# Macaron block: two gated half feed-forwards around causal multi-head attention

A Trainium2 kernel in raw Bass, and a series of changes to it. Each change is traced through the code, then its result is given.

Each batch row runs a gated feed-forward with token shift, causal attention over 16 heads in 8 pairs, and a second gated feed-forward. `C` is 256 and the 2048 tokens go in four chunks of 512, or sixteen blocks of 128, with the residual kept in `x_sb`. TensorE does transposes and matmuls into the PSUM tensors `pa` to `pd`. ScalarE evacuates them with activations, VectorE does normalisation, mixing and adds, GpSimd does powers, masks and scaling, and the sync engine moves data. Every engine runs its own stream, and counted semaphores order them; some counts are raised once at the start so that first waits pass.

## The inputs

The reference program's inputs, by name, type and shape:

~~~text
L0_attn_x: float32 [2, 2048, 256]
L0_attn_Wq: float32 [256, 256]
L0_attn_bq: float32 [256]
L0_attn_Wk: float32 [256, 1024]
L0_attn_bk: float32 [1024]
L0_attn_Wv: float32 [256, 1024]
L0_attn_bv: float32 [1024]
L0_attn_Wo: float32 [1024, 256]
L0_attn_bo: float32 [256]
L0_attn_Wc: float32 [16, 64]
L0_ffn_W_r: float32 [256, 256]
L0_ffn_W_k: float32 [256, 256]
L0_ffn_W_v: float32 [256, 256]
L0_ffn_mu_r: float32 [256]
L0_ffn_mu_k: float32 [256]
~~~

## The kernel

This version passes the check below. Parts that the changes do not touch are left out, as marked.

~~~python
import concourse.bass as bass
from concourse import mybir
from contextlib import ExitStack
def macaron_block(nc, x, out, ffn_wr, ffn_wk, ffn_wv, mu_r, mu_k, wq, bq, wk_t, bk, wc_t, wv, bv, wo, bo,
                  qk_scratch, shift_scratch, den_scratch, rden_scratch):
    fp32, bf16, i32 = mybir.dt.float32, mybir.dt.bfloat16, mybir.dt.int32
    ALU, ACT, AX = mybir.AluOpType, mybir.ActivationFunctionType, mybir.AxisListType
    P = 128
    C = wq.shape[2]
    BATCH = qk_scratch.shape[0]
    T = x.shape[0] // BATCH
    KT = C // P
    CH = 512
    NCH = T // CH
    BPC = CH // P
    NBLK = T // P
    HEADS, LAT = 16, 64
    HD = C // HEADS
    PAIRS = HEADS // 2
    PRODUCTS = ((0, 0), (0, 1), (0, 2), (1, 0), (1, 1), (2, 0))
    QROWS = len(PRODUCTS) * HD + 1
    SCALE = LAT ** -0.5
    EPS = 1e-5
    SAFE = 35.0 / SCALE
    MARGIN = 1.01
    MASKED = -3.0e38
    UNITS = []
# ... lines 28 to 30 left out
    NU = len(UNITS)
    FIRST = [u for u in range(NU) if u == 0 or UNITS[u - 1][0] != UNITS[u][0]]
    LAST = [u for u in range(NU) if u == NU - 1 or UNITS[u + 1][0] != UNITS[u][0]]
    DIAG = [sum(UNITS[v][3] for v in range(u)) for u in range(NU)]
    NDIAG = NCH * BPC
    NP_BUF = 4
    PV_LAG = 3
    GROUPS = NCH // 2
    assert NU % NP_BUF == 0 and NU % 2 == 0
    ctx = ExitStack()
    with ctx:
        def sb(name, shape, dt=fp32):
            return ctx.enter_context(nc.sbuf_tensor(name, shape, dt))
        def sem(name):
            return ctx.enter_context(nc.semaphore(name))
# ... lines 46 to 73 left out
        def view(t, k, n, shape):
            flat = t[:].rearrange("p a b -> p (a b)")[:, 2 * k:2 * (k + n)].bitcast(fp32)
            return flat.rearrange("p (a b) -> p a b", a=shape[0])
        W = CH * KT
# ... lines 78 to 96 left out
        pa, pb, pc, pd = (ctx.enter_context(nc.psum_tensor(n, [P, 2, CH], fp32)) for n in ("pa", "pb", "pc", "pd"))
# ... lines 98 to 101 left out
        consts_set, ident_set, kc_done, kc_copied = sem("consts_set"), sem("ident_set"), sem("kc_done"), sem("kc_copied")
        x_loaded = [sem(f"x_loaded{c}") for c in range(NCH)]
        out_stored = [sem(f"out_stored{c}") for c in range(NCH)]
        dve_step, waited = sem("dve_step"), sem("waited")
        stats_ready, rstd_ready, xn_ready = sem("stats_ready"), sem("rstd_ready"), sem("xn_ready")
        pool_step = sem("pool_step")
        xnt_made, xnt_copied = sem("xnt_made"), sem("xnt_copied")
        mixed = sem("mixed")
        gate_made, gate_ready = sem("gate_made"), sem("gate_ready")
        k_made, k_relu, kact_ready = sem("k_made"), sem("k_relu"), sem("kact_ready")
        ffn_made, ffn_read, ffn_added = sem("ffn_made"), sem("ffn_read"), sem("ffn_added")
        q_made, kp_made, v_made = sem("q_made"), sem("kp_made"), sem("v_made")
        q_copied, kp_copied, squares = sem("q_copied"), sem("kp_copied"), sem("squares")
        v_stored, q_split, k_split = sem("v_stored"), sem("q_split"), sem("k_split")
        q_saved, k_saved = sem("q_saved"), sem("k_saved")
        norms_made, norms_read = sem("norms_made"), sem("norms_read")
        bound_inputs, bound_ready, shift_ready, shift_saved = (
            sem("bound_inputs"), sem("bound_ready"), sem("shift_ready"), sem("shift_saved"))
        over_ready, over_counted, flag_ready = sem("over_ready"), sem("over_counted"), sem("flag_ready")
        pair_loaded = [sem(f"pair_loaded{i}") for i in range(2)]
        ones_rows = sem("ones_rows")
        scored, exped, masked, summed, valued = sem("scored"), sem("exped"), sem("masked"), sem("summed"), sem("valued")
        y_copied, den_made, den_copied = sem("y_copied"), sem("den_made"), sem("den_copied")
        den_sent, den_back, rden_made, rden_sent, rden_back = (
            sem("den_sent"), sem("den_back"), sem("rden_made"), sem("rden_sent"), sem("rden_back"))
        y_scaled, bo_added, o_made, o_added = sem("y_scaled"), sem("bo_added"), sem("o_made"), sem("o_added")
        g_loaded, g_scored, g_read, g_max, g_sent, g_step = (
            sem("g_loaded"), sem("g_scored"), sem("g_read"), sem("g_max"), sem("g_sent"), sem("g_step"))
        LN_TURNS, FFN_TURNS = 3 * NCH, 2 * NCH
        V_TILES = NBLK * HEADS * LAT // CH
        def ln(b, st, c):
            return b * LN_TURNS + (st * NCH + c)
        def ff(b, w, c):
            return b * FFN_TURNS + (w * NCH + c)
        def the_pair_before(pp):
            return nc.s_assert_within(pp * 2 - 1, 0, PAIRS - 1,
                                      skip_runtime_bounds_check_because="the first turn is left out")
        def wait_alone(eng, s, count):
            eng.wait_ge(s, count)
            eng.sem_inc(waited, 1)
        G_TURNS, G_STEPS = 2 * NBLK, 4
# ... lines 143 to 146 left out
        def g_turn(b, p, i):
            return (b * PAIRS + p) * G_TURNS + i
        O_BANKS = 6
        LOADS = 16 * (2 * len(PRODUCTS) + 2)
        block = ctx.enter_context(nc.Block())
        @block.sync
        def _(sp):
            for s, n in ((q_saved, 16), (k_saved, 16), (g_sent, 16), (den_sent, 48)):
                sp.sem_inc(s, n)
            def load_x0(c):
                rows = x[c * CH:(c + 1) * CH, :].rearrange("(n p) c -> p n c", p=P)
                sp.dma_start(x_sb[:, c * BPC:(c + 1) * BPC, :], rows).then_inc(x_loaded[c], 16)
            load_x0(0)
            sp.dma_start(wk_raw, wk_t).then_inc(wk_loaded, 16)
            sp.dma_start(b_k_raw[:], bk).then_inc(wk_loaded, 16)
            sp.wait_ge(wc_zeroed, 1)
            for i in range(2):
                sp.dma_start(wc_pair[i * LAT:(i + 1) * LAT, i * HD:(i + 1) * HD], wc_t).then_inc(wc_loaded, 16)
            for dst, src in ((mur, mu_r), (muk, mu_k), (w_r, ffn_wr), (w_k, ffn_wk), (w_v, ffn_wv)):
                sp.dma_start(dst[:], src).then_inc(w_loaded, 16)
            for c in range(1, NCH):
                load_x0(c)
            for dst, src in ((w_q, wq), (b_q, bq), (w_val, wv), (w_o, wo)):
                sp.dma_start(dst[:], src).then_inc(attn_w_loaded, 16)
            sp.dma_start(b_val[:], bv.to_broadcast([P, HEADS * LAT])).then_inc(attn_w_loaded, 16)
            sp.dma_start(b_o[:], bo.to_broadcast([P, C])).then_inc(attn_w_loaded, 16)
            def part_rows(b, p, what, part):
                src = qk_scratch[b, what, part, bass.ds(p * (2 * HD), 2 * HD), :]
                return src.rearrange("(h d) t -> d h t", h=2)
            def load_pair(b, p, par):
                for s, (qp, kp) in enumerate(PRODUCTS):
                    rows = slice(s * HD, (s + 1) * HD)
                    sp.dma_start(qs[par][rows, :, :], part_rows(b, p, 0, qp)).then_inc(pair_loaded[par], 16)
                    sp.dma_start(ks[par][rows, :, :], part_rows(b, p, 1, kp)).then_inc(pair_loaded[par], 16)
                src = shift_scratch[b, bass.ds(p * 2, 2), :].rearrange("(o h) t -> o h t", o=1)
                sp.dma_start(qs[par][QROWS - 1:QROWS, :, :], src).then_inc(pair_loaded[par], 16)
                sp.dma_start(vb[par][:].rearrange("p a b -> p (a b)"),
                             slots[:, bass.ds(p, 1), :].rearrange("p o n -> p (o n)")).then_inc(pair_loaded[par], 16)
            def reciprocals(n):
# ... lines 186 to 194 left out
                for h in range(2):
                    src = rden_scratch.rearrange("g (c h) n -> h (g c) n", h=2)[h:h + 1]
                    sp.dma_start(rden[h * LAT:(h + 1) * LAT, :, :],
                                 src.to_broadcast([LAT, NCH, CH])).then_inc(rden_back, 16)
            def load_x(row, c):
                rows = x[bass.ds(row * T + c * CH, CH), :].rearrange("(n p) c -> p n c", p=P)
                sp.dma_start(x_sb[:, c * BPC:(c + 1) * BPC, :], rows).then_inc(x_loaded[c], 16)
            with sp.Fori(0, BATCH) as b:
                for c in range(NCH):
                    for what, parts, split, saved in ((0, q_parts, q_split, q_saved), (1, k_parts, k_split, k_saved)):
                        sp.wait_ge(split, b * NCH + (c + 1))
                        dst = qk_scratch[b, what, :, :, c * CH:(c + 1) * CH].rearrange("s (f p) t -> p (s f) t", p=P)
                        sp.dma_start(dst, parts.rearrange("p s f t -> p (s f) t")).then_inc(saved, 16)
                sp.wait_ge(shift_ready, b + 1)
                sp.dma_start(shift_scratch[b], shift).then_inc(shift_saved, 16)
# ... lines 210 to 215 left out
                with sp.If(general > 0):
                    with sp.Fori(0, PAIRS) as p:
# ... lines 218 to 223 left out
                        with nc.allow_non_contiguous_dma(reason="a column of maxima becomes a row"):
                            sp.dma_start(dst, g_shift[:]).then_inc(g_sent, 16)
                        wait_alone(sp, g_sent, (b * PAIRS + p) * 16 + 32)
                with sp.Else():
# ... lines 228 to 242 left out
                for c in range(NCH):
                    sp.wait_ge(ffn_added, ff(b, 1, c) + 1)
                    rows = out[bass.ds(b * T + c * CH, CH), :].rearrange("(n p) c -> p n c", p=P)
                    sp.dma_start(rows, x_sb[:, c * BPC:(c + 1) * BPC, :]).then_inc(out_stored[c], 16)
# ... lines 247 to 253 left out
        def _(pe):
            mm = nc.tensor.matmul
            def transposes(b, st, c):
                pe.wait_ge(xn_ready, ln(b, st, c) + 1)
                pe.wait_ge(xnt_copied, ln(b, st, c) + 1)
                for ft in range(KT):
                    for i in range(BPC):
                        last = nc.tensor.transpose(pa[:, ft, i * P:(i + 1) * P], xn[c % 2][:, i, ft * P:(ft + 1) * P],
                                                   ident[:])
                last.then_inc(xnt_made, 1)
            def ffn(b, w):
                for c in range(NCH):
                    if w == 1 and c == NCH - 1:
                        with pe.If(b < BATCH - 1):
                            transposes(b + 1, 0, 0)
                    pe.wait_ge(mixed, ff(b, w, c) + 1 + 1)
                    pe.wait_ge(gate_ready, ff(b, w, c) + 1)
                    if w == 1 and c == 0:
                        pe.wait_ge(o_added, b * NBLK + NBLK)
                    for i in range(BPC):
                        for kt in range(KT):
                            last = mm(pc[:, i // 2, (i % 2) * C:(i % 2 + 1) * C], x_r[c % 2][:, kt, i * P:(i + 1) * P],
                                      w_r[:, kt, :], start=kt == 0, stop=kt == KT - 1)
                    last.then_inc(gate_made, 1)
                    pe.wait_ge(k_relu, ff(b, w, c) + 1)
                    for mt in range(KT):
                        for kt in range(KT):
                            last = mm(pb[:, mt, :], w_k[:, kt, mt * P:(mt + 1) * P], x_k[c % 2][:, kt, :],
                                      start=kt == 0, stop=kt == KT - 1)
                    last.then_inc(k_made, 1)
                    if c + 2 < NCH:
                        transposes(b, 2 * w, c + 2)
                    elif w == 0:
                        transposes(b, 1, c + 2 - NCH)
                    elif c == NCH - 1:
                        with pe.If(b < BATCH - 1):
                            transposes(b + 1, 0, 1)
                    pe.wait_ge(kact_ready, ff(b, w, c) + 1)
                    pe.wait_ge(ffn_read, ff(b, w, c) + 1)
                    for i in range(BPC):
                        for kt in range(KT):
                            last = mm(pd[:, i // 2, (i % 2) * C:(i % 2 + 1) * C], kact[c % 2][:, kt, i * P:(i + 1) * P],
                                      w_v[:, kt, :], start=kt == 0, stop=kt == KT - 1)
                    last.then_inc(ffn_made, 1)
            def value_tile(b, half, c, i):
                tile = half * NBLK + c * BPC + i
                if tile >= 2:
                    pe.wait_ge(v_stored, b * V_TILES + (tile - 1))
                for kt in range(KT):
                    last = mm(pd[:, tile % 2, :], xt[c][:, kt, i * P:(i + 1) * P],
                              w_val[:, kt, half * CH:(half + 1) * CH], start=kt == 0, stop=kt == KT - 1)
                last.then_inc(v_made, 1)
            def projections(b):
                for c in range(NCH):
                    turn = b * NCH + c
                    pe.wait_ge(xnt_copied, ln(b, 1, c) + 1 + 1)
                    if c == 0:
                        pe.wait_ge(k_relu, ff(b, 0, NCH - 1) + 1 + 1)
                        pe.wait_ge(gate_ready, ff(b, 0, NCH - 1) + 1 + 1)
                    else:
                        pe.wait_ge(norms_read, turn)
                    for what, (dst, wt, made) in enumerate(((pb, w_q, q_made), (pc, w_kc, kp_made))):
                        if dst is pc and c > 0:
                            pe.wait_ge(kp_copied, turn)
                        for mt in range(KT):
                            for kt in range(KT):
                                last = mm(dst[:, mt, :], wt[:, kt, mt * P:(mt + 1) * P], xt[c][:, kt, :],
                                          start=kt == 0, stop=kt == KT - 1)
                        last.then_inc(made, 1)
                        if c == 0 and what == 0:
                            pe.wait_ge(ffn_read, ff(b, 0, NCH - 1) + 1 + 1)
                        for i in range(2):
                            value_tile(b, 0, c, 2 * what + i)
                    if c + 2 < NCH:
                        transposes(b, 1, c + 2)
                    pe.wait_ge(squares, turn * 2 + 2)
                    for what in range(2):
                        for ft in range(KT):
                            last = mm(pb[0:HEADS, what, :], head_rows[:, ft, :], sq[what][:, ft, :],
                                      start=ft == 0, stop=ft == KT - 1)
                    last.then_inc(norms_made, 1)
                for c in range(NCH):
                    for i in range(BPC):
                        value_tile(b, 1, c, i)
                    if c == 0:
                        pe.wait_ge(over_ready, b + 1)
                        wait_alone(pe, norms_read, (b + 1) * NCH)
                        mm(pb[0:1, 0, 0:1], over[:], ones[0:HEADS, 0:1], start=True, stop=True)\
                            .then_inc(over_counted, 1)
            def score(n, par, u):
                c, j, off, _ = UNITS[u]
                pe.wait_ge(exped, n * NU + (u + 1))
                for h in range(2):
                    last = mm(scores[u % 2][:, h, off:], ks[par][0:QROWS, h, j * P:(j + 1) * P],
                              qs[par][0:QROWS, h, c * CH + off:(c + 1) * CH], start=True, stop=True)
                last.then_inc(scored, 1)
            def value(n, par, u):
                c, j, off, diag = UNITS[u]
                if u in FIRST:
                    pe.wait_ge(y_copied, n * NCH + (c + 1))
                if diag:
                    pe.wait_ge(masked, n * NDIAG + (DIAG[u] + 1))
                else:
                    pe.wait_ge(exped, n * NU + (u + 2 + 1))
                for h in range(2):
                    last = mm(pc[h * LAT:(h + 1) * LAT, c % 2, off:], vb[par][:, j, h * LAT:(h + 1) * LAT],
                              probs[u % NP_BUF][:, h, off:], start=u in FIRST, stop=u in LAST)
                last.then_inc(valued, 1)
            def denominators(n, g):
                last_unit = LAST[2 * g + 1]
                pe.wait_ge(summed, n * NU + (last_unit + NP_BUF + 1))
                pe.wait_ge(den_copied, n * GROUPS + (g + 1))
                for r in range(4):
                    last = mm(pd[32 * r:32 * (r + 1), g, :], ones[:], acc[2 * g + r // 2][:, r % 2, :],
                              start=True, stop=True)
                last.then_inc(den_made, 1)
            pe.wait_ge(ident_set, 1)
            pe.sem_inc(valued, NP_BUF)
            pe.sem_inc(den_made, GROUPS)
            transposes(0, 0, 0)
            pe.wait_ge(wk_loaded, 32)
            pe.wait_ge(wc_loaded, 32)
            for p in range(PAIRS):
                for ct in range(KT):
                    mm(pc[:, ct, p * 2 * HD:(p + 1) * 2 * HD], wk_raw[:, p, ct * P:(ct + 1) * P], wc_pair[:],
                       start=True, stop=True)
            per = P // (2 * HD)
            for p in range(PAIRS):
                r = p % per
                last = mm(pb[32 * r:32 * (r + 1), 0, p // per:p // per + 1], wc_pair[:], b_k_raw[:, p:p + 1],
                          start=True, stop=True)
            last.then_inc(kc_done, 1)
            pe.wait_ge(w_loaded, 16 * 5)
            pe.wait_ge(consts_set, 3)
            transposes(0, 0, 1)
            pe.wait_ge(kc_copied, 2)
            with pe.Fori(0, BATCH) as b:
                ffn(b, 0)
                pe.wait_ge(attn_w_loaded, 16 * 6)
                projections(b)
                wait_alone(pe, flag_ready, b + 1)
                general = pe.value_load(flag[0:1, 0:1], min_val=0, max_val=HEADS)
                with pe.If(general > 0):
                    with pe.Fori(0, PAIRS) as p:
                        loads = len(PRODUCTS) * 32
                        wait_alone(pe, g_loaded, (b * PAIRS + p) * loads + loads)
                        for i in range(G_TURNS):
                            h, blk = divmod(i, NBLK)
                            pe.wait_ge(g_read, g_turn(b, p, i) + 1)
                            for k in range(blk // BPC + 1):
# ... lines 404 to 408 left out
                with pe.Else():
                    pe.sem_inc(g_scored, PAIRS * G_TURNS)
                wait_alone(pe, ones_rows, b * 2 + 2)
                def arrived(n_half, par):
                    pe.wait_ge(pair_loaded[par], n_half * LOADS + LOADS)
# ... lines 414 to 443 left out
                for first in range(0, NBLK, O_BANKS):
                    blks = range(first, min(first + O_BANKS, NBLK))
                    for p in range(PAIRS):
                        if first == 0:
                            pe.wait_ge(y_scaled, b * PAIRS + (p + 1) + 1)
                        for blk in blks:
                            if p == 0 and first > 0:
                                pe.wait_ge(o_added, b * NBLK + (blk - O_BANKS + 1))
                            last = mm(banks[2 + blk % O_BANKS][:, 0:C], slots[:, p, blk * P:(blk + 1) * P],
                                      w_o[:, p, :], start=p == 0, stop=p == PAIRS - 1)
# ... lines 454 to 459 left out
        def _(act):
            A = nc.scalar.activation
            def copy_xnt(b, st, c):
                act.wait_ge(xnt_made, ln(b, st, c) + 1)
                act.wait_ge(mixed, ff(b, st // 2, c) + 1 if st != 1 else ff(b, 1, 0) + 1)
                dst = xt[c] if st == 1 else xnt[c % 2][:, :, 1:CH + 1]
                A(dst, pa[:], ACT.Copy).then_inc(xnt_copied, 1)
            def ffn(b, w):
                for c in range(NCH):
                    if w == 1 and c == NCH - 1:
                        with act.If(b < BATCH - 1):
                            copy_xnt(b + 1, 0, 0)
                    act.wait_ge(gate_made, ff(b, w, c) + 1)
                    if c >= 2:
                        act.wait_ge(ffn_read, ff(b, w, c - 1) + 1)
                    A(gate[c % 2].rearrange("p (a b) c -> p a (b c)", a=2), pc[:], ACT.Sigmoid).then_inc(gate_ready, 1)
                    act.wait_ge(k_made, ff(b, w, c) + 1)
                    if c >= 2:
                        act.wait_ge(ffn_made, ff(b, w, c - 1))
                    A(kact[c % 2][:], pb[:], ACT.Relu).then_inc(k_relu, 1)
                    act.wait_ge(k_relu, ff(b, w, c) + 1 + 1)
                    A(kact[c % 2][:], kact[c % 2][:], ACT.Square).then_inc(kact_ready, 1)
                    if c + 2 < NCH:
                        copy_xnt(b, 2 * w, c + 2)
                    elif w == 0:
                        copy_xnt(b, 1, c + 2 - NCH)
                    elif c == NCH - 1:
                        with act.If(b < BATCH - 1):
                            copy_xnt(b + 1, 0, 1)
            def y_copy(n, p, c):
                act.wait_ge(valued, n * NU + (LAST[c] + NP_BUF + 1))
                dst = slots[:, bass.ds(p, 1), c * CH:(c + 1) * CH].rearrange("p o n -> p (o n)")
                A(dst, pc[:, c % 2, :], ACT.Copy).then_inc(y_copied, 1)
            def den_copy(n, g):
                act.wait_ge(den_made, n * GROUPS + (g + GROUPS + 1))
                act.wait_ge(den_sent, n * (16 * GROUPS) + 48)
                A(den[:, g, :], pd[:, g, :], ACT.Copy).then_inc(den_copied, 1)
# ... lines 497 to 502 left out
            act.wait_ge(kc_done, 1)
            A(w_kc[:], pc[:, :, 0:C], ACT.Copy).then_inc(kc_copied, 1)
            A(b_kc[:], pb[:, 0, 0:KT], ACT.Copy).then_inc(kc_copied, 1)
            act.wait_ge(kc_copied, 2)
            copy_xnt(0, 0, 1)
            with act.Fori(0, BATCH) as b:
                ffn(b, 0)
                act.wait_ge(attn_w_loaded, 16 * 6)
                for c in range(NCH):
                    turn = b * NCH + c
                    for what, (src, dst, bias, made, copied) in enumerate(((pb, qf, b_q, q_made, q_copied),
                                                                           (pc, kf, b_kc, kp_made, kp_copied))):
                        act.wait_ge(made, turn + 1)
                        if c > 0:
                            act.wait_ge((q_split, k_split)[what], turn)
                        for mt in range(KT):
                            last = A(dst[:, mt, :], src[:, mt, :], ACT.Identity, bias=bias[:, mt:mt + 1])
# ... lines 520 to 522 left out
                    else:
                        act.wait_ge(ffn_read, ff(b, 1, 0) + 1)
                    for what, (src, copied) in enumerate(((qf, q_copied), (kf, kp_copied))):
                        act.wait_ge(copied, turn + 1)
                        A(sq[what], src, ACT.Square).then_inc(squares, 1)
                    if c + 2 < NCH:
                        copy_xnt(b, 1, c + 2)
# ... lines 530 to 562 left out
        def _(pool):
            g = nc.gpsimd
            g.memset(wc_pair[:], 0.0).then_inc(wc_zeroed, 1)
            pool.sem_inc(y_scaled, 1)
            g.memset(ident[:], 0.0).then_inc(pool_step, 1)
            g.memset(ones[:], 1.0).then_inc(consts_set, 1)
            g.memset(eps_half[:], -0.5).then_inc(pool_step, 1)
            g.memset(head_rows[:], 1.0).then_inc(pool_step, 1)
            g.memset(tri[:], 0.0).then_inc(pool_step, 1)
            pool.wait_ge(pool_step, 4)
            g.affine_select(out=ident[:], in_=ident[:], compare_op=ALU.not_equal, fill=1.0, base=0,
                            pattern=[[-1, P]], channel_multiplier=1).then_inc(ident_set, 1)
            g.affine_select(out=tri[:], in_=tri[:], compare_op=ALU.is_ge, fill=MASKED, base=0,
                            pattern=[[-1, P]], channel_multiplier=1).then_inc(consts_set, 1)
            hr = head_rows[:]
            g.affine_select(out=hr, in_=hr, compare_op=ALU.is_ge, fill=0.0, base=0,
                            pattern=[[P, KT], [-HD, HEADS]], channel_multiplier=1).then_inc(pool_step, 1)
            pool.wait_ge(pool_step, 5)
            g.affine_select(out=hr, in_=hr, compare_op=ALU.is_ge, fill=0.0, base=HD - 1,
                            pattern=[[-P, KT], [HD, HEADS]], channel_multiplier=-1).then_inc(consts_set, 1)
            def ln_power(b, st, c):
                turn = ln(b, st, c)
                wait_alone(pool, stats_ready, turn + 1)
                g.tensor_scalar(rstd[:, c % 2, :], mv[:, c % 2, :, 1], EPS, None, ALU.add).then_inc(pool_step, 1)
                pool.wait_ge(pool_step, turn + 6)
                g.tensor_tensor(rstd[:, c % 2, :], rstd[:, c % 2, :], eps_half[:], ALU.pow).then_inc(rstd_ready, 1)
            for c in range(2):
                ln_power(0, 0, c)
            with pool.Fori(0, BATCH) as b:
                for st in range(2):
                    for c in range(2 if st == 0 else 0, NCH):
                        ln_power(b, st, c)
                pool.wait_ge(xn_ready, ln(b, 1, NCH - 1) + 1)
                pool.wait_ge(attn_w_loaded, 16 * 6)
                for i in range(NBLK):
                    g.tensor_tensor(x_sb[:, i, :], x_sb[:, i, :], b_o[:], ALU.add).then_inc(bo_added, 1)
                wait_alone(pool, k_saved, b * (16 * NCH) + 16 * NCH + 16)
                wait_alone(pool, q_saved, b * (16 * NCH) + 16 * NCH + 16)
                wait_alone(pool, bo_added, (b + 1) * NBLK)
                for i in range(2):
                    g.memset(ks[i][QROWS - 1:QROWS, :, :], 1.0).then_inc(ones_rows, 1)
                    wait_alone(pool, ones_rows, b * 2 + (i + 1))
                def scale_y(n, p):
                    pool.wait_ge(rden_back, n * 32 + 32)
                    pool.wait_ge(y_copied, n * NCH + (NCH + 2))
                    y = slots[:, bass.ds(p, 1), :].rearrange("p o n -> p (o n)")
                    g.tensor_tensor(y, y, rden[:].rearrange("p a b -> p (a b)"), ALU.mult).then_inc(y_scaled, 1)
                with pool.Fori(0, PAIRS // 2) as pp:
                    n0 = b * PAIRS + pp * 2
                    for par in range(2):
                        for u, (c, j, off, diag) in enumerate(UNITS):
                            if diag:
                                wait_alone(pool, exped, (n0 + par) * NU + (u + 3))
                                tile = probs[u % NP_BUF][:, :, off:off + P]
                                g.affine_select(out=tile, in_=tile, compare_op=ALU.is_ge, fill=0.0, base=0,
# ... lines 618 to 631 left out
        def _(dve):
            v = nc.vector
            count = [0]
            def link(b, ins, alone=False):
                count[0] += 1
                ins.then_inc(dve_step, 1)
                (wait_alone if alone else type(dve).wait_ge)(dve, dve_step, b * STEPS + count[0])
            def ln_stats(b, st, c, ahead=False):
                if st == 0:
                    dve.wait_ge(x_loaded[c], b * 16 + 16)
                elif st == 1:
                    dve.wait_ge(ffn_added, ff(b, 0, c) + 1)
                else:
                    dve.wait_ge(o_added, b * NBLK + (c + 1) * BPC)
                for i in range(BPC):
                    last = v.bn_stats(stats[:, c % 2, i, :], x_sb[:, c * BPC + i, :])
# ... lines 648 to 651 left out
            def ln_apply(b, st, c):
                turn = ln(b, st, c)
                dve.wait_ge(rstd_ready, turn + 1)
                if c >= 2 or st > 0:
                    dve.wait_ge(xnt_made, turn - 1)
                for i in range(BPC):
                    last = v.tensor_scalar(xn[c % 2][:, i, :], x_sb[:, c * BPC + i, :], mv[:, c % 2, i, 0:1],
                                           rstd[:, c % 2, i:i + 1], ALU.subtract, ALU.mult)
                last.then_inc(xn_ready, 1)
            def mix(b, w, c, ahead=False):
                cur, old = xnt[c % 2], xnt[(c + 1) % 2]
                now = b - 1 if ahead else b
                dve.wait_ge(xnt_copied, ln(b, 2 * w, c) + 1 + 1)
                if c == 0:
                    link(now, v.memset(cur[:, :, 0:1], 0.0))
                else:
                    link(now, v.tensor_copy(cur[:, :, 0:1], old[:, :, CH:CH + 1]))
                if c >= 2 or ahead:
                    dve.wait_ge(k_made, ff(b, w, c - 1))
                link(now, v.tensor_tensor(diff, cur[:, :, 1:CH + 1], cur[:, :, 0:CH], ALU.subtract))
                for dst, mu in ((x_r, mur), (x_k, muk)):
                    for kt in range(KT):
                        last = v.scalar_tensor_tensor(dst[c % 2][:, kt, :], diff[:, kt, :], mu[:, kt:kt + 1],
                                                      cur[:, kt, 0:CH], ALU.mult, ALU.add)
                last.then_inc(mixed, 1)
            def add_ffn(b, w, c):
                dve.wait_ge(ffn_made, ff(b, w, c) + 1)
                dve.wait_ge(gate_ready, ff(b, w, c) + 1 + 1)
                if c > 0:
                    dve.wait_ge(ffn_added, ff(b, w, c))
                v.scalar_tensor_tensor(prod, pd[:].rearrange("p a (b c) -> p (a b) c", c=C), 0.5,
                                       gate[c % 2], ALU.mult, ALU.mult).then_inc(ffn_read, 1)
                dve.wait_ge(ffn_read, ff(b, w, c) + 1 + 1)
                xc = x_sb[:, c * BPC:(c + 1) * BPC, :]
                ins = v.tensor_tensor(xc, xc, prod, ALU.add)
                ins.then_inc(ffn_added, 1)
            def normalise(b, st, c, ahead=False):
                ln_stats(b, st, c, ahead)
                ln_apply(b, st, c)
            def ffn(b, w):
                normalise(b, 2 * w, 2)
                for c in range(NCH):
                    if c + 1 < NCH:
                        mix(b, w, c + 1)
                    if c + 3 < NCH:
                        normalise(b, 2 * w, c + 3)
                    elif w == 0:
                        normalise(b, 1, c + 3 - NCH)
                    elif c >= 2:
                        with dve.If(b < BATCH - 1):
                            normalise(b + 1, 0, c - 2, ahead=True)
                            if c == NCH - 1:
                                mix(b + 1, 0, 0, ahead=True)
                    add_ffn(b, w, c)
            def store_v(b, half, c, i):
                tile, blk, per = half * NBLK + c * BPC + i, c * BPC + i, PAIRS // 2
                dve.wait_ge(v_made, b * V_TILES + (tile + 1))
                dst = slots[:, half * per:(half + 1) * per, blk * P:(blk + 1) * P]
                v.tensor_tensor(dst, pd[:, tile % 2, :].rearrange("p (a b) -> p a b", a=per),
                                b_val[:, half * CH:(half + 1) * CH].rearrange("p (a b) -> p a b", a=per),
                                ALU.add).then_inc(v_stored, 1)
            dve.wait_ge(w_loaded, 16 * 5)
            dve.wait_ge(consts_set, 3)
            dve.sem_inc(summed, NP_BUF)
            for s in (ffn_read, mixed, g_read):
                dve.sem_inc(s, 1)
            normalise(0, 0, 0)
            mix(0, 0, 0)
            normalise(0, 0, 1)
            lead = count[0]
            with dve.Fori(0, BATCH) as b:
                ffn(b, 0)
                dve.wait_ge(attn_w_loaded, 16 * 6)
                for c in range(NCH):
# ... lines 726 to 728 left out
                    for what, (src, parts, copied, saved, split) in enumerate((
# ... lines 730 to 734 left out
                        link(b, v.tensor_copy(parts[:, 1], rest[what][:]))
                        v.tensor_tensor(parts[:, 2], rest[what][:], parts[:, 1], ALU.subtract).then_inc(split, 1)
                        for i in range(2):
                            store_v(b, 0, c, 2 * what + i)
                    dve.wait_ge(norms_made, turn + 1)
                    v.tensor_copy(qnorm[:, c * CH:(c + 1) * CH], pb[0:HEADS, 0, :])
                    v.tensor_reduce(kmax4[:, c:c + 1], pb[0:HEADS, 1, :], AX.X, ALU.max).then_inc(norms_read, 1)
                dve.wait_ge(norms_read, (b + 1) * NCH)
                v.tensor_reduce(kmax[:], kmax4[:], AX.X, ALU.max).then_inc(bound_inputs, 1)
# ... lines 744 to 751 left out
                dve.wait_ge(over_counted, b + 1)
                v.tensor_copy(flag[:], pb[0:1, 0, 0:1]).then_inc(flag_ready, 1)
                wait_alone(dve, flag_ready, b + 1)
                for c in range(1, NCH):
# ... lines 756 to 765 left out
                            def g_link(ins, step):
                                ins.then_inc(g_step, 1)
                                dve.wait_ge(g_step, turn * G_STEPS + step)
# ... lines 769 to 785 left out
                def invert(n):
                    dve.wait_ge(den_back, n * 16 + 16)
                    v.reciprocal(rden_c[:], den_c[:]).then_inc(rden_made, 1)
# ... lines 789 to 809 left out
                                    invert(n0)
                invert(b * PAIRS + (PAIRS - 1))
                dve.wait_ge(bo_added, (b + 1) * NBLK)
                for blk in range(NBLK):
                    dve.wait_ge(o_made, b * NBLK + (blk + 1))
                    v.tensor_tensor(x_sb[:, blk, :], x_sb[:, blk, :], banks[2 + blk % O_BANKS][:, 0:C],
                                    ALU.add).then_inc(o_added, 1)
                    if blk in (O_BANKS - 1, 2 * O_BANKS - 1):
                        normalise(b, 2, blk // O_BANKS)
                    if blk == 2 * O_BANKS - 1:
                        mix(b, 1, 0)
                ffn(b, 1)
            assert count[0] == STEPS + lead, count[0] - lead
STEPS = 53
_IN = ["x", "ffn_wr", "ffn_wk", "ffn_wv", "mu_r", "mu_k", "wq", "bq", "wk_t", "bk", "wc_t", "wv", "bv", "wo", "bo"]
def _layout(inputs):
    import numpy as np
    a = {k.removeprefix("L0_"): np.asarray(v) for k, v in inputs.items()}
    def rows(w, n=128):
        return np.ascontiguousarray(w.reshape(-1, n, w.shape[-1]).transpose(1, 0, 2))
    def cols(v, n=128):
        return np.ascontiguousarray(v.reshape(-1, n).T)
# ... lines 832 to 840 left out
def kernel(**inputs):
# ... lines 842 to 848 left out
    ins = [nc.dram_tensor(f"in_{k}", arrays[f"in_{k}"].shape, mybir.dt.from_np(arrays[f"in_{k}"].dtype),
                          kind="ExternalInput").ap() for k in _IN]
    out = nc.dram_tensor("out", (batch * t, c), mybir.dt.float32, kind="ExternalOutput").ap()
    qk = nc.dram_tensor("qk_scratch", (batch, 2, 3, c, t), mybir.dt.bfloat16, kind="Internal").ap()
    shift = nc.dram_tensor("shift_scratch", (batch, heads, t), mybir.dt.bfloat16, kind="Internal").ap()
    den = nc.dram_tensor("den_scratch", (2, 4, 512), mybir.dt.float32, kind="Internal").ap()
    rden = nc.dram_tensor("rden_scratch", (2, 4, 512), mybir.dt.float32, kind="Internal").ap()
# ... lines 856 to 859 left out
~~~

## The check

Each version is built for the chip and then run in the instruction-level simulator with its race detector on. The run must end, and the outputs must be finite and agree with the reference within bounds. A version can fail by a data race (a PSUM bank conflict among them), a semaphore race, a deadlock, NaN or inf, wrong values, a read of memory that it has not written, or a refusal by the build. The simulator fills memory that was never written with NaN and refuses most reads of bytes that still belong to an earlier tile.

## Change 1, to the kernel above

~~~diff
--- before.py
+++ after.py
@@ -370,12 +370,9 @@
             pe.wait_ge(ident_set, 1)
             pe.sem_inc(valued, NP_BUF)
             pe.sem_inc(den_made, GROUPS)
-            transposes(0, 0, 0)
-            pe.wait_ge(wk_loaded, 32)
-            pe.wait_ge(wc_loaded, 32)
             for p in range(PAIRS):
                 for ct in range(KT):
-                    mm(pc[:, ct, p * 2 * HD:(p + 1) * 2 * HD], wk_raw[:, p, ct * P:(ct + 1) * P], wc_pair[:],
+                    mm(pa[:, ct, p * 2 * HD:(p + 1) * 2 * HD], wk_raw[:, p, ct * P:(ct + 1) * P], wc_pair[:],
                        start=True, stop=True)
             per = P // (2 * HD)
             for p in range(PAIRS):
@@ -385,9 +382,10 @@
             last.then_inc(kc_done, 1)
             pe.wait_ge(w_loaded, 16 * 5)
             pe.wait_ge(consts_set, 3)
-            transposes(0, 0, 1)
             pe.wait_ge(kc_copied, 2)
             with pe.Fori(0, BATCH) as b:
+                for c in range(2):
+                    transposes(b, 0, c)
                 ffn(b, 0)
                 pe.wait_ge(attn_w_loaded, 16 * 6)
                 projections(b)
~~~

The change sends the `wk_raw` products to `pa`, removes TensorE's waits on `wk_loaded` and `wc_loaded`, and issues `transposes(b, 0, c)` for two chunks at the start of each batch iteration. Two things are to be checked: whether `w_kc` is copied from products of fully loaded operands, and whether each turn of `xnt_made` is raised once, in the order its waiters count.

`sp.dma_start(wk_raw, wk_t).then_inc(wk_loaded, 16)` is the only printed write of `wk_raw`, and `wk_loaded` tells that it has landed. TensorE's stream now opens with `pe.wait_ge(ident_set, 1)`, two `sem_inc` lines, and then the matmul on `wk_raw[:, p, ct * P:(ct + 1) * P]`. `ident_set` comes from GpSimd after memsets and an `affine_select`, none of which waits for a DMA. `transposes(0, 0, 0)`, with its wait on `xn_ready`, no longer stands between. The first matmul can therefore take its weights while the load, queued behind chunk 0 of `x`, is still in flight, and read SBUF bytes that nothing has written.

Further faults lie later, these two among them. `A(w_kc[:], pc[:, :, 0:C], ACT.Copy)` still reads `pc` although the products go to `pa`, but it waits for `kc_done`, which is raised behind these matmuls. At the second place, `ffn(b, 1)` still issues `transposes(b + 1, 0, 0)` and `transposes(b + 1, 0, 1)`, so every batch after the first raises those two `xnt_made` turns twice. The `wk_raw` read comes before both.

Verdict: it reads memory that it has not written, or goes out of bounds.

Result: the version read memory that it had not written, or went out of bounds.

~~~text
RuntimeError: Attempt to read data for sbuf tensor slots (id: 27) accessed memory that's uninitialized
~~~

## Change 2, to the kernel above

~~~diff
--- before.py
+++ after.py
@@ -667,7 +667,7 @@
                 else:
                     link(now, v.tensor_copy(cur[:, :, 0:1], old[:, :, CH:CH + 1]))
                 if c >= 2 or ahead:
-                    dve.wait_ge(k_made, ff(b, w, c - 1))
+                    dve.wait_ge(gate_made, ff(b, w, c - 1))
                 link(now, v.tensor_tensor(diff, cur[:, :, 1:CH + 1], cur[:, :, 0:CH], ALU.subtract))
                 for dst, mu in ((x_r, mur), (x_k, muk)):
                     for kt in range(KT):
@@ -710,8 +710,6 @@
                 v.tensor_tensor(dst, pd[:, tile % 2, :].rearrange("p (a b) -> p a b", a=per),
                                 b_val[:, half * CH:(half + 1) * CH].rearrange("p (a b) -> p a b", a=per),
                                 ALU.add).then_inc(v_stored, 1)
-            dve.wait_ge(w_loaded, 16 * 5)
-            dve.wait_ge(consts_set, 3)
             dve.sem_inc(summed, NP_BUF)
             for s in (ffn_read, mixed, g_read):
                 dve.sem_inc(s, 1)
~~~

The change makes `mix` wait on `gate_made` instead of `k_made` at the same count, and drops VectorE's opening waits on `w_loaded` and `consts_set`. Two things are to be checked: whether the matmuls reading the earlier contents of `x_k[c % 2]` are complete before `mix` overwrites it, and whether `mur` and `muk` have landed before `mix(0, 0, 0)` reads them.

`mix(b, w, c)` with `c >= 2` overwrites `x_k[c % 2]`, last read by the `w_k` matmuls of chunk `c - 2`. `gate_made` at `ff(b, w, c - 1)` reaches only as far as that chunk's gate matmuls, issued ahead of them. VectorE, however, reaches this call at loop step `c - 1`, behind `add_ffn(b, w, c - 2)`, which waited for that chunk's `ffn_made`. The Trainium skill's page "TensorE: Matmul & The Clock Gate" has matmuls complete in program order, and the `ffn_made` group stands behind the `k_made` group. The `ahead` call likewise follows `add_ffn(b, 1, 2)`, the last chunk on `x_k[0]`. The first place holds.

`mur` and `muk` are the first two of five DMAs that raise `w_loaded`. Up to the first `scalar_tensor_tensor` of `mix(0, 0, 0)` VectorE now waits, in the printed lines, for `x_loaded[0]`, `rstd_ready`, `xnt_copied` and its own `dve_step`. `xnt_copied` follows `transposes(0, 0, 0)`, which TensorE issues before its own `pe.wait_ge(w_loaded, 16 * 5)`, and `x_loaded[0]` counts a different DMA. No link of the chain includes `w_loaded`. The first `scalar_tensor_tensor` reads `mur` unordered against the DMA writing it.

Verdict: it fails with a data race.

Result: the version failed with a data race.

~~~text
RaceCondition: Single-core race (core 0)
READ(mur) without proper synchronization with prior op WRITE(mur) that updates w_loaded to 16, but this READ only waited on w_loaded >= 0. The prior op is SDMA packets on HWDGE queue of SP (qSPDynamicHW) engines 0,1,2,3,4,5,6,7,8,9,10,11,12,13,14,15 (#5 on engine 0).
Prior Instruction I-62 :  SP DMACopy out=[dt.float32@mur_set:[[2, 128], [1, 2]]] in=[dt.float32@in_mu_r_set:[[2, 128], [1, 2]]] queue=qSPDynamicHW mode=Copy oob_is_err=True cce_op=AluOpType.bypass single_packet=False ant_dge_precooked=True  update:S[w_loaded]+=16
[cut]
~~~

## Change 3, to the kernel above

~~~diff
--- before.py
+++ after.py
@@ -312,7 +312,7 @@
                         pe.wait_ge(gate_ready, ff(b, 0, NCH - 1) + 1 + 1)
                     else:
                         pe.wait_ge(norms_read, turn)
-                    for what, (dst, wt, made) in enumerate(((pb, w_q, q_made), (pc, w_kc, kp_made))):
+                    for dst, wt, made in ((pb, w_q, q_made), (pc, w_kc, kp_made)):
                         if dst is pc and c > 0:
                             pe.wait_ge(kp_copied, turn)
                         for mt in range(KT):
@@ -320,10 +320,10 @@
                                 last = mm(dst[:, mt, :], wt[:, kt, mt * P:(mt + 1) * P], xt[c][:, kt, :],
                                           start=kt == 0, stop=kt == KT - 1)
                         last.then_inc(made, 1)
-                        if c == 0 and what == 0:
-                            pe.wait_ge(ffn_read, ff(b, 0, NCH - 1) + 1 + 1)
-                        for i in range(2):
-                            value_tile(b, 0, c, 2 * what + i)
+                    if c == 0:
+                        pe.wait_ge(ffn_read, ff(b, 0, NCH - 1) + 1 + 1)
+                    for i in range(BPC):
+                        value_tile(b, 0, c, i)
                     if c + 2 < NCH:
                         transposes(b, 1, c + 2)
                     pe.wait_ge(squares, turn * 2 + 2)
~~~

The change issues both the `w_q` and `w_kc` projections of a chunk before its four value tiles, and moves the `ffn_read` wait behind both projections. Two things are to be checked: whether `pc` has no pending reader when the `w_kc` matmuls write it at `c == 0`, and whether the `v_made` and `v_stored` waits stay free of a cycle with `store_v` in its unchanged order.

At `c == 0`, `pc` last held the gate matmuls of `ffn(b, 0)`, and its reader is the Sigmoid that raises `gate_ready`. TensorE's very first gate matmuls ask for count 1 before any Sigmoid has run, so the count runs one ahead. `pe.wait_ge(gate_ready, ff(b, 0, NCH - 1) + 1 + 1)` asks for `8 * b + 5`, which covers the fourth Sigmoid, and it stands before both projections. The moved `ffn_read` wait guards `pd`, which `add_ffn` reads, and it still precedes the first value tile. Later chunks keep `pe.wait_ge(kp_copied, turn)`.

Tile `t` from 2 on waits for the store of tile `t - 2`. Tiles `4c` and `4c + 1` thus need only stores of the previous chunk. Tiles `4c + 2` and `4c + 3` need the stores of `4c` and `4c + 1`, which VectorE makes in its `what == 0` half. That half consumes a projection and two `v_made` counts, and TensorE has issued both projections and both tiles by then. The `what == 1` half takes the last two tiles. Every wait points to work issued earlier, so no circle closes.

Verdict: it passes the check.

Result: the version passed the check.

## Change 4, to the kernel above

~~~diff
--- before.py
+++ after.py
@@ -816,8 +816,7 @@
                                     ALU.add).then_inc(o_added, 1)
                     if blk in (O_BANKS - 1, 2 * O_BANKS - 1):
                         normalise(b, 2, blk // O_BANKS)
-                    if blk == 2 * O_BANKS - 1:
-                        mix(b, 1, 0)
+                mix(b, 1, 0)
                 ffn(b, 1)
             assert count[0] == STEPS + lead, count[0] - lead
 STEPS = 53
~~~

The change moves `mix(b, 1, 0)` from inside the output-block loop, after block `2 * O_BANKS - 1`, to just behind that loop. Two things are to be checked: whether the remaining `o_made` and `o_added` steps can complete without the `mixed` increment of `mix(b, 1, 0)`, and whether the `dve_step` counts that `link` waits for still match the order in which VectorE issues its steps.

`O_BANKS` is 6, so the old place was behind block 11, and blocks 12 to 15 now come first. Their matmuls wait through `pe.wait_ge(o_added, b * NBLK + (blk - O_BANKS + 1))` for 7 to 10 adds of this batch, which VectorE has made before block 11. Their adds wait only for `o_made`. The waits that need the increment of `mix(b, 1, 0)`, at `8 * b + 6`, are TensorE's in `ffn(b, 1)` and ScalarE's in `copy_xnt(b, 2, 1)`. Neither feeds an output block, and `ffn(b, 1)` asks for all sixteen `o_added` steps anyway. The four steps complete, and `mixed` follows.

`link` takes its number from `count[0]` in the order the code is built, and waits for that number at once. `mix(b, 1, 0)` holds two such steps, the memset and the subtraction into `diff`. Between its old and new place lie only blocks 12 to 15, and `normalise` runs at blocks 5 and 11 alone, so no `link` call is crossed. Both steps keep their numbers, and the total per iteration stays at `STEPS` = 53.

Verdict: it passes the check.

Result: the version passed the check.
